# A change to a kernel

A Trainium2 kernel in Tile for eight cores. Each change is traced through the code before it is run; then its result is given, and at the end why.

## The inputs

From the reference program:

~~~python
kernel_name = 'mk_audio_tower_d2_tok_audfeat1024_r4_413e8f'
~~~

The reference program's inputs, by name, type and shape, before any split over the cores:

~~~text
x: bfloat16 [8, 128, 256]
L0_tok_W: bfloat16 [256, 128]
L0_tok_b: bfloat16 [256]
L0_attn_Wq: bfloat16 [256, 256]
L0_attn_Wk: bfloat16 [256, 256]
L0_attn_Wv: bfloat16 [256, 256]
L0_attn_Wo: bfloat16 [256, 256]
L0_attn_bo: bfloat16 [256]
L0_ffn_gate_w: bfloat16 [8, 256]
L0_ffn_gate_b: bfloat16 [8]
L0_ffn_w1: bfloat16 [8, 256, 1024]
L0_ffn_b1: bfloat16 [8, 1024]
L0_ffn_w2: bfloat16 [8, 1024, 256]
L0_ffn_b2: bfloat16 [8, 256]
L1_attn_ln_gamma: bfloat16 [256]
L1_attn_ln_beta: bfloat16 [256]
L1_attn_Wq: bfloat16 [256, 256]
L1_attn_bq: bfloat16 [256]
L1_attn_Wk: bfloat16 [256, 256]
L1_attn_bk: bfloat16 [256]
L1_attn_Wv: bfloat16 [256, 256]
L1_attn_bv: bfloat16 [256]
L1_attn_Wo: bfloat16 [256, 256]
L1_attn_bo: bfloat16 [256]
L1_attn_mu: bfloat16 [1, 1, 1, 1]
L1_ffn_weight: bfloat16 [256, 256]
L1_ffn_bias: bfloat16 [256]
~~~

## The kernel

This version passes the check below.

~~~python
import contextlib
import itertools
import math
import concourse.bass as bass
import concourse.tile as tile
from concourse import mybir
from concourse.kernels.custom_comms.operand import get_peer_info
from concourse.libnrt import ArmIdentity
F32 = mybir.dt.float32
BF = mybir.dt.bfloat16
F16 = mybir.dt.float16
I16 = mybir.dt.int16
I32 = mybir.dt.int32
ACT = mybir.ActivationFunctionType
ALU = mybir.AluOpType
AX = mybir.AxisListType
D = 256
T = 256
H = 16
E = 8
HID = 1024
LIMIT = 60.0
LN_EXP_SET = "natural_log_exp_and_others"
def input_shard_spec():
    return {"x": (("core_a", "core_b", "hbm"), None, None)}
def kernel(tc, ins, outs):
    nc = tc.nc
    groups = [list(range(8))]
    out = outs[0]
    with contextlib.ExitStack() as es:
        cp = es.enter_context(tc.sbuf_pool(name="const", bufs=1))
        wk = es.enter_context(tc.sbuf_pool(name="work", bufs=2))
        pa = es.enter_context(tc.psum_pool(name="pa", bufs=3))
        pn = es.enter_context(tc.psum_pool(name="pn", bufs=2))
        psc = es.enter_context(tc.psum_pool(name="psc", bufs=3))
        def PA(shape, dt=F32, name="pA"):
            return pa.tile(shape, dt, tag="A", name=name)
        def PN(shape, dt=F32, name="pN"):
            return pn.tile(shape, dt, tag="N", name=name)
        def PS(shape, dt=F32, name="pS"):
            return psc.tile(shape, dt, tag="S", name=name)
        kept = {}
        def ct(shape, dt, name):
            if name not in kept:
                kept[name] = cp.tile(shape, dt, name=name)
            return kept[name]
        x_sb = cp.tile([128, T], BF, name="x_sb")
        nc.sync.dma_start(out=x_sb[:], in_=ins["x"][0, :, :])
        tokw = cp.tile([128, 2, 128], BF, name="tokw")
        nc.scalar.dma_start(out=tokw[:], in_=ins["L0_tok_W"][:, :].rearrange("(c p) k -> p c k", p=128))
        raw = {}
        def load_w(nm, eng):
            t = cp.tile([128, 2, D], BF, name="raw_" + nm)
            eng.dma_start(out=t[:], in_=ins[nm][:, :].rearrange("(c p) k -> p c k", p=128))
            raw[nm] = t
        load_w("L0_attn_Wk", nc.sync)
        tokb = cp.tile([1, D], BF, name="tokb")
        nc.scalar.dma_start(out=tokb[:], in_=ins["L0_tok_b"][:].unsqueeze(0))
        load_w("L0_attn_Wq", nc.sync)
        load_w("L0_attn_Wv", nc.sync)
        def load(shape, src, name):
            t = cp.tile(shape, BF, name=name)
            nc.sync.dma_start(out=t[:], in_=src)
            return t
        w1 = []
        w2 = []
        def load_expert(e):
            w1.append(load([128, 2, HID], ins["L0_ffn_w1"][e, :, :].rearrange("(c p) h -> p c h", p=128), f"w1_{e}"))
            w2.append(load([128, 8, D], ins["L0_ffn_w2"][e, :, :].rearrange("(c p) o -> p c o", p=128), f"w2_{e}"))
        load_w("L0_attn_Wo", nc.sync)
        load_expert(0)
        gw = load([8, D], ins["L0_ffn_gate_w"][:, :], "gw")
        b1r = load([64, 128], ins["L0_ffn_b1"][:, :].rearrange("e (c p) -> (e c) p", p=128), "b1r")
        bo0 = load([1, D], ins["L0_attn_bo"][:].unsqueeze(0), "bo0")
        load_expert(1)
        gb = load([128, E], ins["L0_ffn_gate_b"][:].unsqueeze(0).to_broadcast([128, E]), "gb")
        b2 = load([8, D], ins["L0_ffn_b2"][:, :], "b2")
        load_w("L1_attn_Wq", nc.sync)
        load_w("L1_attn_Wk", nc.sync)
        load_expert(2)
        load_w("L1_attn_Wv", nc.sync)
        load_w("L1_attn_Wo", nc.sync)
        load_w("L1_ffn_weight", nc.sync)
        load_expert(3)
        vrows = cp.tile([10, 128], BF, name="vrows")
        for i, nm in enumerate(("L1_attn_ln_gamma", "L1_attn_ln_beta", "L1_attn_bq", "L1_attn_bk", "L1_attn_bv")):
            nc.sync.dma_start(out=vrows[2 * i:2 * i + 2, :], in_=ins[nm][:].rearrange("(c p) -> c p", p=128))
        load_expert(4)
        bo1 = load([1, D], ins["L1_attn_bo"][:].unsqueeze(0), "bo1")
        nmu = load([128, 1], ins["L1_attn_mu"][0, 0, 0, :].unsqueeze(0).to_broadcast([128, 1]), "nmu")
        ffb = load([128, D], ins["L1_ffn_bias"][:].unsqueeze(0).to_broadcast([128, D]), "ffb")
        for e in range(5, E):
            load_expert(e)
        pid = nc.sync.partition_id()
        nc.scalar.preload_act_table_set(LN_EXP_SET)
        idb = cp.tile([128, 128], BF, name="idb")
        nc.gpsimd.memset(idb[:].bitcast(F32), 0.0)
        nc.gpsimd.affine_select(out=idb[:], in_=idb[:], compare_op=ALU.not_equal, fill=1.0, base=0,
                                pattern=[[-1, 128]], channel_multiplier=1)
        idf = cp.tile([128, 128], F32, name="idf")
        nc.gpsimd.tensor_copy(idf[:], idb[:])
        dec = cp.tile([128, T], F32, name="dec")
        nc.vector.memset(dec[:], 0.9)
        eps1 = cp.tile([128, 1], F32, name="eps1")
        nc.vector.memset(eps1[:], 1e-5)
        eps2 = cp.tile([128, 1], F32, name="eps2")
        nc.vector.memset(eps2[:], 1e-11)
        ln05 = cp.tile([128, 1], F32, name="ln05")
        nc.vector.memset(ln05[:], math.log(0.05))
        ones1 = cp.tile([1, 128], BF, name="ones1")
        nc.vector.memset(ones1[:], 1.0)
        twenty = cp.tile([1, 128], BF, name="twenty")
        nc.vector.memset(twenty[:], 20.0)
        def zeros(shape, name, eng):
            t = cp.tile(shape, BF, name=name)
            n = 1
            for s in shape[1:]:
                n *= s
            eng.memset(t[:].bitcast(F32), 0.0)
            return t
        cmask = cp.tile([128, 128], BF, name="cmask")
        nc.gpsimd.memset(cmask[:], 1.0)
        nc.gpsimd.affine_select(out=cmask[:], in_=cmask[:], compare_op=ALU.is_ge, fill=0.0, base=0,
                                pattern=[[1, 128]], channel_multiplier=-1)
        par = cp.tile([128, 2], F32, name="par")
        nc.gpsimd.memset(par[:], 0.0)
        for j in range(4):
            nc.gpsimd.memset(par[32 * j:32 * j + 16, 0:1], 1.0)
        nc.gpsimd.tensor_scalar(par[:, 1:2], par[:, 0:1], -1.0, 1.0, ALU.mult, ALU.add)
        vext = [[cp.tile([128, H, 17], BF, name=f"vext{i}{t}") for t in range(2)] for i in range(2)]
        for i in range(2):
            for t in range(2):
                nc.gpsimd.memset(vext[i][t][:, :, 16:17], 1.0)
        hsel = cp.tile([128, 8], F32, name="hsel")
        nc.gpsimd.memset(hsel[:], 1.0)
        nc.gpsimd.affine_select(out=hsel[:], in_=hsel[:], compare_op=ALU.is_ge, fill=0.0, base=0,
                                pattern=[[-16, 8]], channel_multiplier=1)
        nc.gpsimd.affine_select(out=hsel[:], in_=hsel[:], compare_op=ALU.is_ge, fill=0.0, base=15,
                                pattern=[[16, 8]], channel_multiplier=-1)
        mneg = zeros([128, 4, 128], "mneg", nc.gpsimd)
        nc.gpsimd.affine_select(out=mneg[:], in_=mneg[:], compare_op=ALU.is_ge, fill=-1e30, base=0,
                                pattern=[[0, 4], [-1, 128]], channel_multiplier=1)
        hselb = cp.tile([128, 8], BF, name="hselb")
        nc.gpsimd.tensor_copy(hselb[:], hsel[:])
        ones8 = cp.tile([8, 1], F32, name="ones8")
        nc.gpsimd.memset(ones8[:], 1.0)
        mrow = cp.tile([128, 1], F32, name="mrow")
        nc.gpsimd.tensor_copy(mrow[:], idf[:, 16:17])
        for j in range(1, 4):
            nc.gpsimd.tensor_tensor(mrow[:], mrow[:], idf[:, 32 * j + 16:32 * j + 17], ALU.add)
        ones1f = cp.tile([1, 128], F32, name="ones1f")
        nc.gpsimd.memset(ones1f[:], 1.0)
        x10 = wk.tile([128, 2], F32, name="x10")
        nc.vector.tensor_scalar(x10[:, 0:1], x_sb[:, 0:1], 10.0, None, ALU.mult)
        nc.vector.tensor_scalar(x10[:, 1:2], x_sb[:, T - 1:T], 10.0, None, ALU.mult)
        zf = wk.tile([128, T], F32, name="zf", bufs=1)
        zb = wk.tile([128, T], F32, name="zb", bufs=1)
        nc.vector.tensor_tensor_scan(zf[:], dec[:], x_sb[:], x10[:, 0:1], ALU.mult, ALU.add)
        nc.vector.tensor_tensor_scan(zb[:, ::-1], dec[:], x_sb[:, ::-1], x10[:, 1:2], ALU.mult, ALU.add)
        z = wk.tile([128, T], BF, name="z", bufs=1)
        nc.vector.tensor_tensor(z[:], zf[:], zb[:], ALU.add)
        tokwT = cp.tile([128, D], BF, name="tokwT")
        ps = PA([128, 2, 128], BF)
        for c in range(2):
            turned = nc.tensor.transpose(ps[:, c, :], tokw[:, c, :], idb[:])
        nc.scalar.copy(tokwT[:], ps[:].rearrange("p c k -> p (c k)"))
        def run(gen):
            for _ in gen:
                pass
        def chain(*gens):
            for g in gens:
                yield from g
        def wT(nm, dst, eng, pad=False, scale=None, pool=PS):
            r = raw[nm]
            ps = pool([128, 2, D], BF, name="psw")
            for k in range(2):
                for c in range(2):
                    nc.tensor.transpose(ps[:, k, c * 128:(c + 1) * 128], r[:, c, k * 128:(k + 1) * 128], idb[:])
            if pad:
                d, s = dst[:, :, :, 0:16], ps[:].rearrange("p k (h d) -> p k h d", d=16)
            else:
                d, s = dst[:], ps[:]
            if eng is nc.vector:
                nc.vector.tensor_scalar(d, s, 1.0 if scale is None else scale, None, ALU.mult)
            elif scale is None:
                nc.scalar.copy(d, s)
            else:
                nc.scalar.mul(d, s, scale)
            return dst
        last_evac = [None]
        def evac(eng, dst, src):
            if eng is nc.vector:
                last_evac[0] = nc.vector.tensor_copy(dst, src)
            else:
                last_evac[0] = nc.scalar.copy(dst, src)
        def norm(t, src, e_scale, e_bias, box, dt=BF, lnb=0.0, after=(), after_ln=(), after_xn=()):
            st = wk.tile([128, 6], F32, name=f"st{t}")
            mv = wk.tile([128, 2], F32, name=f"mv{t}")
            with contextlib.ExitStack() as order:
                for i in after:
                    order.enter_context(tc.issue_after(i.ins))
                nc.vector.bn_stats(out=st[:], in_=src)
            box["aggr"] = marks["aggr"] = nc.vector.bn_aggr(out=mv[:], in_=st[:])
            rs = wk.tile([128, 1], F32, name=f"rs{t}")
            rl = wk.tile([128, 1], F32, name=f"rl{t}")
            with contextlib.ExitStack() as order:
                for i in after_ln:
                    order.enter_context(tc.issue_after(i.ins))
                nc.scalar.activation(rl[:], mv[:, 1:2], ACT.Ln, bias=e_bias, scale=e_scale)
            box["rs"] = marks["rs"] = nc.scalar.activation(rs[:], rl[:], ACT.Exp, scale=-0.5, bias=lnb)
            yield
            xn = wk.tile([128, D], dt, name=f"xn{t}_{dt}")
            with contextlib.ExitStack() as order:
                for get in after_xn:
                    order.enter_context(tc.issue_after(get().ins))
                marks["xn"] = nc.vector.tensor_scalar(xn[:], src, mv[:, 0:1], rs[:], ALU.subtract, ALU.mult)
            box["xn"] = xn
            yield
        def flip(xn, dst, eng):
            ps = PS([128, 2, 128], BF, name="psx")
            for c in range(2):
                marks["flip"] = nc.tensor.transpose(ps[:, c, :], xn[:, c * 128:(c + 1) * 128], idb[:])
            evac(eng, dst[:], ps[:])
            return last_evac[0]
        def values(li, t, xT, wv, eng):
            pv = PA([128, D], name="pv")
            for k in range(2):
                nc.tensor.matmul(pv[:], lhsT=xT[:, k, :], rhs=wv[:, k, :], start=(k == 0), stop=(k == 1))
            evac(eng, vext[li][t][:, :, 0:16], pv[:].rearrange("p (h d) -> p h d", d=16))
        def project(li, t, xT, wq, wk_, wv, bq, bk):
            q = ct([128, 2, 128], BF, f"q{li}{t}")
            k2 = [ct([128, 2, 128], BF, f"k{li}{t}{i}") for i in range(2)]
            pk = PA([128, 2, 128], name="pk")
            pq = PA([128, 2, 128], name="pq")
            for ps, w in ((pk, wk_), (pq, wq))[::1 - 2 * li]:
                for c in range(2):
                    for k in range(2):
                        nc.tensor.matmul(ps[:, c, :], lhsT=w[:, k, c * 128:(c + 1) * 128], rhs=xT[:, k, :],
                                         start=(k == 0), stop=(k == 1))
            yield
            if bq is None:
                nc.scalar.copy(q[:], pq[:])
                for pr in range(2):
                    nc.vector.tensor_scalar(k2[pr][:], pk[:], par[:, pr:pr + 1], None, ALU.mult)
            else:
                for c in range(2):
                    nc.scalar.activation(q[:, c, :], pq[:, c, :], ACT.Identity, bias=bq[:, c:c + 1])
                for c in range(2):
                    for pr in range(2):
                        nc.vector.tensor_scalar(k2[pr][:, c, :], pk[:, c, :], bk[:, c:c + 1], par[:, pr:pr + 1], ALU.add, ALU.mult)
            yield
            if (li, t) == (1, 0):
                values(li, t, xT, wv, nc.vector)
                yield
        def score_pair(q, k2, jp, both=None):
            s = [next(both)([128, 4, 128], name="sc") for b in range(2)] if both else \
                [PS([128, 4, 128], name=f"s{b}") for b in range(2)]
            for c in range(2):
                for pr in range(2):
                    for b in range(2):
                        r = 32 * (2 * jp + b)
                        marks["sc"] = nc.tensor.matmul(s[b][:, 2 * c + pr, :], lhsT=k2[pr][r:r + 32, c, :], rhs=q[r:r + 32, c, :],
                                         start=True, stop=True)
            return s, [[2 * (4 * (i // 2) + 2 * jp + b) + i % 2 for i in range(4)] for b in range(2)]
        def score_pair_padded(q, k, jp):
            s = [PS([128, 4, 128], name=f"s{b}") for b in range(2)]
            for g in range(4):
                for b in range(2):
                    r = 32 * (2 * jp + b)
                    nc.tensor.matmul(s[b][:, g, :], lhsT=k[r:r + 32, g, :], rhs=q[r:r + 32, g, :], start=True, stop=True)
            return s, [[4 * g + 2 * jp + b for g in range(4)] for b in range(2)]
        marks = {}
        def after(name):
            return tc.issue_after(marks[name].ins) if name else contextlib.nullcontext()
        class Attend:
            def __init__(self, li, t, num=None):
                self.li, self.t = li, t
                self.num = PN([128, H, 17], name=f"num{t}") if num is None else num
                self.first = True
            def add(self, heads, kt, p):
                for i, hh in enumerate(heads):
                    self.last = nc.tensor.matmul(self.num[:, hh, :], lhsT=p[:, i, :], rhs=vext[self.li][kt][:, hh, :],
                                                 start=self.first, stop=True, skip_group_check=True)
                    self.first = False
        def block0(att, pair, kt, late=nc.gpsimd, hold=0, behind=False):
            done = []
            for jp in range(2):
                with contextlib.ExitStack() as order:
                    if behind:
                        order.enter_context(tc.issue_after(marks["mm"].ins))
                    s, heads = pair(kt, att.t, jp)
                for b in range(2):
                    p = ct([128, 4, 128], BF, f"P{kt}{att.t}{jp}{b}")
                    nc.scalar.activation(p[:], s[b][:], ACT.Exp)
                    if kt == att.t:
                        eng = nc.vector if kt == 0 else late
                        eng.tensor_tensor(p[:], p[:], cmask[:].unsqueeze(1).to_broadcast([128, 4, 128]), ALU.mult)
                    done.append((heads[b], p))
                yield
            for _ in range(hold):
                yield
            for i, (heads, p) in enumerate(done):
                with after("mm" if att.t else None):
                    att.add(heads, kt, p)
                if hold:
                    yield
        def attn_output(t, h, att, wo, bo, hn, eng, pool=PN):
            rr = wk.tile([128, H, 1], F32, name=f"rr{t}")
            aN = wk.tile([128, H, 16], BF, name=f"aN{t}")
            aT = wk.tile([128, 2, 128], BF, name=f"aT{t}")
            nc.vector.reciprocal(rr[:], att.num[:, :, 16:17])
            marks["aN"] = nc.vector.tensor_tensor(aN[:], att.num[:, :, 0:16], rr[:].to_broadcast([128, H, 16]), ALU.mult)
            yield
            po = pool([128, D], name=f"po{t}")
            pt = PS([128, 2, 128], BF, name="paT")
            for c in range(2):
                marks["T"] = nc.tensor.transpose(pt[:, c, :], aN[:].rearrange("p h d -> p (h d)")[:, c * 128:(c + 1) * 128], idb[:])
            with after("stat" if (att.li, t) == (1, 1) else None):
                evac(eng, aT[:], pt[:])
            with after("mm" if (att.li, t) == (0, 1) else None):
                nc.tensor.matmul(po[:], lhsT=ones1[:], rhs=bo[:], start=True, stop=False)
            yield
            for c in range(2):
                marks["wo"] = nc.tensor.matmul(po[:], lhsT=aT[:, c, :], rhs=wo[:, c, :], start=False, stop=(c == 1))
            with after("top" if (att.li, t) == (1, 1) else None):
                nc.vector.tensor_tensor(hn[:], po[:], h[:], ALU.add)
            yield
        wq0 = cp.tile([128, 2, D], BF, name="wq0")
        wk0 = cp.tile([128, 2, D], BF, name="wk0")
        wv0 = cp.tile([128, 2, D], BF, name="wv0")
        wo0 = cp.tile([128, 2, D], BF, name="wo0")
        gwT = cp.tile([128, 2, E], BF, name="gwT")
        b1T = cp.tile([128, 64], F32, name="b1T")
        h0 = [cp.tile([128, D], F32, name=f"h0_{t}") for t in range(2)]
        xT0 = [cp.tile([128, 2, 128], BF, name=f"xT0_{t}") for t in range(2)]
        def enter0(t, box, after=(), after_ln=(), after_xn=()):
            yield from norm(t, ph[t][:], 0.05 * 0.05, eps1[:], box, lnb=ln05[:], after=after, after_ln=after_ln, after_xn=after_xn)
            box["flip"] = flip(box["xn"], xT0[t], nc.vector)
            yield
            yield from project(0, t, xT0[t], wq0, wk0, wv0, None, None)
        def rest0(t):
            values(0, t, xT0[t], wv0, nc.scalar)
            nc.scalar.mul(h0[t][:], ph[t][:], 0.05)
            yield
        def prep_l0():
            ps = PA([128, 2, E], BF)
            for c in range(2):
                nc.tensor.transpose(ps[:, c, :], gw[:, c * 128:(c + 1) * 128], idb[0:8, 0:8])
            nc.vector.tensor_copy(gwT[:], ps[:])
            yield
            ps = PA([128, 64], BF)
            nc.tensor.transpose(ps[:], b1r[:], idb[0:64, 0:64])
            nc.vector.tensor_copy(b1T[:], ps[:])
            yield
        def safe_pairs():
            wqp = cp.tile([128, 2, H, 32], BF, name="wqp")
            wkp = cp.tile([128, 2, H, 32], BF, name="wkp")
            for d, w in ((wqp, wq0), (wkp, wk0)):
                nc.vector.memset(d[:], 0.0)
                nc.vector.tensor_copy(d[:, :, :, 0:16], w[:].rearrange("p k (h d) -> p k h d", d=16))
            wqf = wqp[:].rearrange("p k h r -> p k (h r)")
            wkf = wkp[:].rearrange("p k h r -> p k (h r)")
            qs = [cp.tile([128, 4, 128], BF, name=f"qS{t}") for t in range(2)]
            ks = [cp.tile([128, 4, 128], BF, name=f"kS{t}") for t in range(2)]
            qm = [cp.tile([128, 4, 128], BF, name=f"qM{t}") for t in range(2)]
            for t in range(2):
                for w, d in ((wqf, qs[t]), (wkf, ks[t])):
                    ps = PA([128, 4, 128], name="pS")
                    for g in range(4):
                        for k in range(2):
                            nc.tensor.matmul(ps[:, g, :], lhsT=w[:, k, g * 128:(g + 1) * 128], rhs=xT0[t][:, k, :],
                                             start=(k == 0), stop=(k == 1))
                    if d is qs[t]:
                        nc.scalar.copy(d[:], ps[:])
                    else:
                        nc.vector.tensor_scalar(d[:], ps[:], mrow[:], None, ALU.add)
            for t in range(2):
                m = wk.tile([128, 2, 4, 4], F32, name="m")
                for kt in range(t + 1):
                    for jp in range(2):
                        s = [PS([128, 4, 128], name=f"s{b}") for b in range(2)]
                        for b in range(2):
                            r = 32 * (2 * jp + b)
                            if kt == t:
                                nc.tensor.matmul(s[b][:], lhsT=idb[:], rhs=mneg[:], start=True, stop=True)
                            for g in range(4):
                                nc.tensor.matmul(s[b][:, g, :], lhsT=qs[t][r:r + 32, g, :], rhs=ks[kt][r:r + 32, g, :],
                                                 start=kt != t, stop=True, skip_group_check=True)
                            nc.vector.tensor_reduce(m[:, kt, :, 2 * jp + b], s[b][:], AX.X, ALU.max)
                if t == 1:
                    nc.vector.tensor_tensor(m[:, 0, :, :], m[:, 0, :, :], m[:, 1, :, :], ALU.max)
                msel = cp.tile([128, 4, 4, 32], BF, name=f"msel{t}")
                nc.vector.memset(msel[:], 0.0)
                nc.vector.tensor_scalar(msel[:, :, :, 16], m[:, 0, :, :], -1.0, None, ALU.mult)
                ps = PA([128, 4, 128], name="pM")
                for g in range(4):
                    for k in range(2):
                        nc.tensor.matmul(ps[:, g, :], lhsT=wqf[:, k, g * 128:(g + 1) * 128], rhs=xT0[t][:, k, :],
                                         start=(k == 0), stop=False)
                    nc.tensor.matmul(ps[:, g, :], lhsT=msel[:, g, :, :].rearrange("p j r -> p (j r)"), rhs=idb[:],
                                     start=False, stop=True)
                nc.scalar.copy(qm[t][:], ps[:])
            return lambda kt, t, jp: score_pair_padded(qm[t], ks[kt], jp)
        flag = cp.tile([1, 1], I32, name="flag")
        sqs = []
        def squares():
            for t in range(2):
                for i, nm in ((0, f"q0{t}"), (1, f"k0{t}0"), (1, f"k0{t}1")):
                    sq = wk.tile([128, 2, 128], BF, name="sq", bufs=6)
                    nc.gpsimd.tensor_tensor(sq[:], kept[nm][:], kept[nm][:], ALU.mult)
                    sqs.append((t, i, sq))
            yield
        def bound():
            nrm = wk.tile([8, 2, 2], F32, name="nrm", bufs=1)
            tops = []
            for i in range(2):
                pn_ = (PS if i == 0 else PA)([8, 2, 2, 128], name="pn")
                first = True
                for t in range(2):
                    for sq in [q for u, j, q in sqs if (u, j) == (t, i)]:
                        for c in range(2):
                            marks["pn"] = nc.tensor.matmul(pn_[:, c, t, :], lhsT=hselb[:], rhs=sq[:, c, :], start=first,
                                                           stop=True, skip_group_check=True)
                            first = False
                tops.append(pn_)
            for i in range(2):
                nc.vector.tensor_reduce(nrm[:, i, :], tops[i][:].rearrange("h c t n -> h c (t n)"), AX.X, ALU.max)
                yield
            over = wk.tile([8, 2], F32, name="over", bufs=1)
            nc.gpsimd.tensor_tensor(over[:], nrm[:, 0, :], nrm[:, 1, :], ALU.mult)
            nc.gpsimd.tensor_scalar(over[:], over[:], LIMIT * LIMIT, None, ALU.is_le)
            yield
            pc_ = PS([1, 1], name="pcnt")
            for c in range(2):
                nc.tensor.matmul(pc_[:], lhsT=ones8[:], rhs=over[:, c:c + 1], start=(c == 0), stop=(c == 1))
            yield
            nc.vector.tensor_scalar(flag[:], pc_[:], 15.5, None, ALU.is_lt)
            yield
        xTm = [cp.tile([128, 2, 128], BF, name=f"xTm{t}") for t in range(2)]
        gate = [cp.tile([128, E], F32, name=f"gate{t}") for t in range(2)]
        acc = [cp.tile([128, D], F32, name=f"acc{t}") for t in range(2)]
        h1 = [cp.tile([128, D], F32, name=f"h1_{t}") for t in range(2)]
        def gating(t):
            box = {}
            yield from norm(t, h1[t][:], 1.0, eps1[:], box)
            flip(box["xn"], xTm[t], nc.vector)
            yield
        def gates(t):
            pl = PS([128, E], name="pl")
            for k in range(2):
                nc.tensor.matmul(pl[:], lhsT=xTm[t][:, k, :], rhs=gwT[:, k, :], start=(k == 0), stop=(k == 1))
            yield
            lg = wk.tile([128, E], F32, name=f"lg{t}")
            top = wk.tile([128, 8], F32, name=f"top{t}")
            nm = wk.tile([128, 1], F32, name=f"nm{t}")
            ssum = wk.tile([128, 1], F32, name=f"ssum{t}")
            nc.vector.tensor_tensor(lg[:], pl[:], gb[:], ALU.add)
            nc.vector.max(out=top[:], in_=lg[:])
            nc.vector.tensor_scalar(nm[:], top[:, 0:1], -1.0, None, ALU.mult)
            nc.scalar.activation(gate[t][:], lg[:], ACT.Exp, bias=nm[:], accum_out=ssum[:])
            yield
            nc.vector.reciprocal(ssum[:], ssum[:])
            nc.vector.tensor_scalar(lg[:], lg[:], top[:, 1:2], ssum[:], ALU.is_ge, ALU.mult)
            nc.vector.tensor_tensor(gate[t][:], gate[t][:], lg[:], ALU.mult)
            yield
            gTp = PS([8, 128], name="gTp")
            nc.tensor.transpose(gTp[:], gate[t][:], idf[:])
            gT = wk.tile([8, 128], BF, name=f"gT{t}")
            nc.vector.tensor_copy(gT[:], gTp[:])
            yield
            pb2 = PS([128, D], name="pb2")
            nc.tensor.matmul(pb2[:], lhsT=gT[:], rhs=b2[:], start=True, stop=True)
            nc.vector.tensor_tensor(acc[t][:], pb2[:], h1[t][:], ALU.add)
            yield
        def experts(items, ahead, bg, quiet=0, pace=1):
            def step():
                if i0 >= quiet:
                    for _ in range(pace):
                        next(bg, None)
            def second(e, t, hT):
                py = PA([128, D], name="py")
                for c in range(8):
                    marks["py"] = nc.tensor.matmul(py[:], lhsT=hT[c // 4][:, c % 4, :], rhs=w2[e][:, c, :], start=(c == 0), stop=(c == 7))
                marks["acc"] = nc.vector.scalar_tensor_tensor(acc[t][:], py[:], gate[t][:, e:e + 1], acc[t][:], ALU.mult, ALU.add)
            prev = None
            for i0, (e, t) in enumerate(items):
                hT = [wk.tile([128, 4, 128], BF, name=f"hT{i}") for i in range(2)]
                for i in range(2):
                    phid = PA([128, 4, 128], name="phid")
                    for c4 in range(4):
                        c = 4 * i + c4
                        for k in range(2):
                            marks["mm"] = nc.tensor.matmul(phid[:, c4, :], lhsT=w1[e][:, k, c * 128:(c + 1) * 128], rhs=xTm[t][:, k, :],
                                             start=(k == 0), stop=(k == 1))
                    o = e * 8 + 4 * i
                    if i == 0:
                        for c4 in range(4):
                            nc.scalar.activation(hT[i][:, c4, :], phid[:, c4, :], ACT.Relu, bias=b1T[:, o + c4:o + c4 + 1])
                    else:
                        nc.vector.tensor_tensor(hT[i][:], phid[:], b1T[:, o:o + 4].unsqueeze(2).to_broadcast([128, 4, 128]),
                                                ALU.add)
                        nc.vector.tensor_scalar(hT[i][:], hT[i][:], 0.0, None, ALU.max)
                    step()
                if prev is None:
                    run(ahead)
                else:
                    second(*prev)
                    step()
                prev = (e, t, hT)
            second(*prev)
        wq1 = cp.tile([128, 2, D], BF, name="wq1")
        wk1 = cp.tile([128, 2, D], BF, name="wk1")
        wv1 = cp.tile([128, 2, D], BF, name="wv1")
        wo1 = cp.tile([128, 2, D], BF, name="wo1")
        wf1 = cp.tile([128, 2, D], BF, name="wf1")
        def prep0():
            for nm, w in (("L1_attn_Wo", wo1), ("L1_ffn_weight", wf1)):
                wT(nm, w, nc.scalar)
                yield
        def quant(dst, src, sc, shp, name, scaled=None):
            a = wk.tile(shp, F16, name="qa" + name, bufs=1)
            m = wk.tile(shp, F16, name="qm" + name, bufs=1)
            if scaled is None:
                nc.vector.tensor_scalar(a[:], src, sc, 448.0, ALU.mult, ALU.min)
            else:
                nc.vector.tensor_scalar(a[:], scaled, 448.0, -448.0, ALU.min, ALU.max)
            yield
            nc.vector.tensor_scalar(m[:].bitcast(I16), a[:].bitcast(I16), 0x7C00, None, ALU.bitwise_and)
            yield
            nc.vector.tensor_scalar(m[:], m[:], 2.0 ** -6, 192.0, ALU.max, ALU.mult)
            yield
            if scaled is None:
                nc.vector.scalar_tensor_tensor(a[:], a[:], -448.0, m[:], ALU.max, ALU.add)
            else:
                nc.vector.tensor_tensor(a[:], a[:], m[:], ALU.add)
            yield
            nc.vector.tensor_tensor(dst, a[:], m[:], ALU.subtract)
            yield
        prep = {}
        def prep1():
            vcp = PS([128, 10], BF)
            nc.tensor.transpose(vcp[:], vrows[:], idb[0:10, 0:10])
            vc = cp.tile([128, 10], F32, name="vc")
            nc.vector.tensor_copy(vc[:], vcp[:])
            yield
            yield
            betab = cp.tile([128, 2], BF, name="betab")
            nc.vector.tensor_copy(betab[:], vc[:, 2:4])
            nmuf = cp.tile([128, 1], F32, name="nmuf")
            nc.vector.tensor_scalar(nmuf[:], nmu[:], -1.0, None, ALU.mult)
            prep["nmuf"] = nmuf
            yield
            yield
            pc = PS([128, 3, 2], name="pc")
            for i, w in enumerate((wq1, wk1, wv1)):
                for c in range(2):
                    for k in range(2):
                        nc.tensor.matmul(pc[:, i, c:c + 1], lhsT=w[:, k, c * 128:(c + 1) * 128], rhs=betab[:, k:k + 1],
                                         start=(k == 0), stop=(k == 1))
            bcol = cp.tile([128, 3, 2], F32, name="bcol")
            nc.vector.tensor_tensor(bcol[:], pc[:], vc[:, 4:10].rearrange("p (i c) -> p i c", c=2), ALU.add)
            nc.vector.tensor_scalar(bcol[:, 0, :], bcol[:, 0, :], 0.25, None, ALU.mult)
            prep["bcol"] = bcol
            bk1 = cp.tile([128, 2], F32, name="bk1")
            nc.vector.tensor_scalar(bk1[:], bcol[:, 1, :], par[:, 1:2], None, ALU.mult)
            prep["bk1"] = bk1
            yield
            vbb = cp.tile([128, 2], BF, name="vbb")
            nc.vector.tensor_copy(vbb[:], bcol[:, 2, :])
            yield
            yield
            pr = PS([1, D], name="pr")
            for c in range(2):
                nc.tensor.matmul(pr[:], lhsT=vbb[:, c:c + 1], rhs=wo1[:, c, :], start=(c == 0), stop=(c == 1))
            bo1b = cp.tile([1, D], BF, name="bo1b")
            nc.vector.tensor_tensor(bo1b[:], pr[:], bo1[:], ALU.add)
            prep["bo1"] = bo1b
            yield
            for k in range(2):
                nc.gpsimd.tensor_scalar(wq1[:, k, :], wq1[:, k, :], vc[:, k:k + 1], 0.25, ALU.mult, ALU.mult)
                nc.gpsimd.tensor_scalar(wk1[:, k, :], wk1[:, k, :], vc[:, k:k + 1], 1.0, ALU.mult, ALU.mult)
                nc.gpsimd.tensor_scalar(wv1[:, k, :], wv1[:, k, :], vc[:, k:k + 1], 1.0, ALU.mult, ALU.mult)
            yield
        def prep2():
            wf = raw["L1_ffn_weight"]
            am = wk.tile([128, 1], F32, name="am")
            with after("acc"):
                nc.vector.tensor_reduce(am[:], wf[:], AX.XY, ALU.max, apply_absolute_value=True)
            yield
            yield
            pt = PS([128, 128], name="pt")
            nc.tensor.matmul(pt[:], lhsT=am[:].to_broadcast([128, 128]), rhs=idf[:], start=True, stop=True)
            wscb = cp.tile([128, 2], F32, name="wscb")
            nc.vector.tensor_reduce(wscb[:, 0:1], pt[:], AX.X, ALU.max)
            nc.vector.tensor_scalar(wscb[:, 0:1], wscb[:, 0:1], 1e-12, None, ALU.max)
            nc.vector.reciprocal(wscb[:, 0:1], wscb[:, 0:1])
            yield
            nc.vector.tensor_scalar(wscb[:, 0:1], wscb[:, 0:1], 448.0, 448.0, ALU.mult, ALU.min)
            nc.vector.reciprocal(wscb[:, 1:2], wscb[:, 0:1])
            prep["wscb"] = wscb
            yield
            wfT = cp.tile([128, 2, D], BF, name="wfT")
            yield from quant(wfT[:], wf1[:], wscb[:, 0:1], [128, 2, D], "w")
            prep["wfT"] = wfT
            yield
        def enter1(t):
            box = {}
            yield from norm(t, acc[t][:], 1.0 + 1e-6, eps2[:], box)
            xT = ct([128, 2, 128], BF, f"xT1_{t}")
            flip(box["xn"], xT, nc.vector)
            yield
            bcol = prep["bcol"]
            yield from project(1, t, xT, wq1, wk1, wv1, bcol[:, 0, :], bcol[:, 1, :])
        units = {}
        exp_rings = itertools.cycle((PS, PA, PN, PS, PA, PS, PA, PN))
        def block1(kt, t, sg=None, eng=None):
            p = ct([128, 4, 4, 128], BF, f"P{kt}{t}_1")
            for jp in range(2):
                s, heads = score_pair(kept[f"q1{t}"], [kept[f"k1{kt}{i}"] for i in range(2)], jp, both=exp_rings if kt + t else None)
                for b in range(2):
                    u = 2 * jp + b
                    nc.scalar.activation(p[:, u, :, :], s[b][:], ACT.Exp)
                    units[(kt, t, jp, b)] = (heads[b], p[:, u, :, :])
                    if sg is not None:
                        eng.tensor_tensor(p[:, u, :, :], p[:, u, :, :], sg[:, u, :, :], ALU.mult)
                    if kt + t and (kt, t, jp) != (1, 1, 1):
                        sc = ct([128, 2 if kt * t else 4, 4, 128], F16, f"sc{kt}{t}")
                        nc.vector.tensor_scalar(sc[:, u, :, :], s[b][:], prep["nmuf"][:], None, ALU.add)
                    yield
        def sigmoid1(kt, t, jps=(0, 1), mul=True, early=False):
            for jp in jps:
                s, heads = score_pair(kept[f"q1{t}"], [kept[f"k1{kt}{i}"] for i in range(2)], jp)
                if early:
                    yield
                for b in range(2):
                    if mul:
                        sg = wk.tile([128, 4, 128], BF, name="sg")[:]
                    else:
                        sg = ct([128, 4, 4, 128], BF, f"sg{kt}{t}")[:, 2 * jp + b, :, :]
                    units["last"] = nc.scalar.activation(sg, s[b][:], ACT.Sigmoid, bias=prep["nmuf"][:])
                    if mul:
                        p = units[(kt, t, jp, b)][1]
                        marks["mul"] = nc.vector.tensor_tensor(p, p, sg, ALU.mult)
                    yield
        def sigmoids(kt, t, a, eng):
            p, sc = kept[f"P{kt}{t}_1"][:, a:a + 2, :, :], kept[f"sc{kt}{t}"][:, a:a + 2, :, :]
            sg = sc.bitcast(BF)
            nc.scalar.activation(sg, sc, ACT.Sigmoid)
            marks["mul"] = eng.tensor_tensor(p, p, sg, ALU.mult)
        wT("L0_attn_Wk", wk0, nc.scalar)
        ph = [PN([128, D], name=f"ph{t}") for t in range(2)]
        for t in range(2):
            with tc.issue_after(turned.ins):
                nc.tensor.matmul(ph[t][:], lhsT=twenty[:], rhs=tokb[:], start=True, stop=False)
        for t in range(2):
            nc.tensor.matmul(ph[t][:], lhsT=z[:, t * 128:(t + 1) * 128], rhs=tokwT[:], start=False, stop=True)
        wT("L0_attn_Wq", wq0, nc.vector, scale=0.25)
        boxes = [{}, {}]
        ent = enter0(0, boxes[0])
        next(ent)
        ent1 = enter0(1, boxes[1], [boxes[0]["aggr"]], [boxes[0]["rs"]], [lambda: boxes[0]["flip"]])
        next(ent1)
        with tc.issue_after(boxes[0]["rs"].ins):
            wT("L0_attn_Wv", wv0, nc.scalar)
        wT("L0_attn_Wo", wo0, nc.vector)
        run(ent)
        def trunk(safe):
            if safe:
                pair = safe_pairs()
            else:
                pair = lambda kt, t, jp: score_pair(kept[f"q0{t}"], [kept[f"k0{kt}{i}"] for i in range(2)], jp)
            att = [None, None]
            att[0] = Attend(0, 0)
            first = block0(att[0], pair, 0)
            next(first)
            if not safe:
                run(rest0(0))
                with after("sc"):
                    run(prep_l0())
            next(first)
            ao = attn_output(0, h0[0], att[0], wo0, bo0, h1[0], nc.vector)
            run(first)
            next(ao)
            if not safe:
                next(ent1)
                next(ent1)
                with tc.issue_after(att[0].last.ins):
                    next(ent1)
            next(ao)
            if not safe:
                with tc.issue_after(last_evac[0].ins):
                    run(ent1)
                with after("T"):
                    wT("L1_attn_Wq", wq1, nc.scalar, pool=PN)
            run(ao)
            if not safe:
                with after("wo"):
                    run(rest0(1))
            att[1] = Attend(0, 1)
            fill = block0(att[1], pair, 0)
            gt = gating(0)
            next(gt)
            with after("wo"), after("rs"):
                next(fill)
            if not safe:
                with after("wo"), after("aggr"):
                    wT("L1_attn_Wk", wk1, nc.vector, pool=PA)
            next(gt)
            run(gt)
            if not safe:
                with after("wo"), tc.issue_after(last_evac[0].ins):
                    wT("L1_attn_Wv", wv1, nc.vector, pool=PA)
            def back0():
                yield from fill
                yield from block0(att[1], pair, 1, nc.vector if safe else nc.gpsimd, 2, True)
                yield from attn_output(1, h0[1], att[1], wo0, bo0, h1[1], nc.vector)
                yield from gating(1)
                yield from gates(1)
                if not safe:
                    yield from squares()
                    yield from prep0()
                    yield from prep1()
            def back1():
                for _ in enter1(0):
                    yield
                    yield
                other = iter(()) if safe else prep2()
                for _ in sigmoid1(0, 0, mul=False):
                    next(other, None)
                    yield
                    next(other, None)
                yield from other
                with tc.issue_after(units["last"].ins):
                    nc.scalar.preload_act_table_set(LN_EXP_SET)
            bg = back0()
            ahead = gates(0)
            for _ in range(3):
                next(ahead)
            experts([(e, 0) for e in range(E)], ahead, bg, 1, 1)
            run(bg)
            bg = back1()
            experts([(e, 1) for e in range(E)], (), bg, 0, 1)
            run(bg)
            own = block1(0, 0, kept["sg00"], nc.vector if safe else nc.gpsimd)
            with after("py"):
                next(own)
            ent = enter1(1)
            next(ent)
            other = iter(()) if safe else bound()
            with after("aggr"), after("py"):
                next(other, None)
            with after("rs"), after("py" if safe else "pn"):
                run(own)
            next(ent)
            next(ent)
            with tc.issue_after(last_evac[0].ins):
                next(other, None)
            run(ent)
            next(other, None)
            run(block1(0, 1))
            rest = block1(1, 0)
            next(rest)
            with after("sc"):
                run(other)
            run(rest)
            run(block1(1, 1))
        att1 = [None, None]
        def add1(kt, t):
            if att1[t] is None:
                att1[t] = Attend(1, t)
            for jp in range(2):
                for b in range(2):
                    heads, p = units[(kt, t, jp, b)]
                    att1[t].add(heads, kt, p)
        trunk(False)
        unsafe = nc.values_load(flag[:], engines=[mybir.EngineType.PE, mybir.EngineType.Activation, mybir.EngineType.DVE],
                                min_val=0, max_val=1, skip_runtime_bounds_check_because="a comparison yields 0 or 1")
        with tc.If(unsafe > 0):
            trunk(True)
        h3 = [cp.tile([128, D], F32, name=f"h3_{t}") for t in range(2)]
        xs = [cp.tile([128, D], F32, name=f"xs{t}") for t in range(2)]
        ams = [None, None]
        def leave1(t):
            yield from attn_output(t, acc[t], att1[t], wo1, prep["bo1"], h3[t], nc.vector)
            st = wk.tile([128, 6], F32, name=f"st{t}")
            mv = wk.tile([128, 2], F32, name=f"mv{t}")
            rs = wk.tile([128, 1], F32, name=f"rs{t}")
            rl = wk.tile([128, 1], F32, name=f"rl{t}")
            ctr = wk.tile([128, D], F32, name=f"ctr{t}", bufs=1)
            am = wk.tile([128, 1], F32, name=f"am{t}", bufs=1)
            with tc.issue_after(marks["aN"].ins):
                nc.vector.bn_stats(out=st[:], in_=h3[t][:])
            marks["stat"] = nc.vector.bn_aggr(out=mv[:], in_=st[:])
            nc.vector.tensor_scalar(ctr[:], h3[t][:], mv[:, 0:1], None, ALU.subtract)
            marks["top"] = nc.vector.tensor_reduce(am[:], ctr[:], AX.X, ALU.max, apply_absolute_value=True)
            yield "stats"
            with tc.issue_after(units["last"].ins):
                nc.scalar.activation(rl[:], mv[:, 1:2], ACT.Ln, bias=eps1[:])
            nc.scalar.activation(rs[:], rl[:], ACT.Exp, scale=-0.5)
            nc.vector.tensor_scalar(am[:], am[:], rs[:], 1.0 if t == 0 else ams[0][:], ALU.mult, ALU.max)
            ams[t] = am
            nc.gpsimd.tensor_scalar(xs[t][:], ctr[:], rs[:], 448.0, ALU.mult, ALU.mult)
        late = sigmoid1(1, 1, (1,), early=True)
        next(late)
        sigmoids(1, 0, 0, nc.vector)
        with after("mul"):
            values(1, 1, kept["xT1_1"], wv1, nc.vector)
        sigmoids(1, 0, 2, nc.vector)
        add1(0, 0)
        add1(1, 0)
        sigmoids(0, 1, 0, nc.gpsimd)
        sigmoids(0, 1, 2, nc.vector)
        lv0 = leave1(0)
        next(lv0)
        next(lv0)
        sigmoids(1, 1, 0, nc.vector)
        run(late)
        with after("mul"):
            next(lv0)
        with tc.issue_after(marks["wo"].ins):
            add1(0, 1)
        add1(1, 1)
        with tc.issue_after(units["last"].ins):
            nc.scalar.preload_act_table_set(LN_EXP_SET)
        lv1 = leave1(1)
        next(lv1)
        run(lv0)
        run(lv1)
        pam = PS([128, 128], name="pam")
        with tc.issue_after(marks["wo"].ins):
            marks["pam"] = nc.tensor.matmul(pam[:], lhsT=ams[1][:].to_broadcast([128, 128]), rhs=idf[:],
                                            start=True, stop=True)
        a2 = cp.tile([128, 1], F32, name="a2")
        marks["a2"] = nc.vector.tensor_reduce(a2[:], pam[:], AX.X, ALU.max)
        every = cp.tile([128, 8], F32, name="every")
        with tc.collective(replica_groups=groups, shared_outs=[every[:]], sems=1) as cc:
            (recv,) = cc.sems
            inc = cc.remote_dma_broadcast_einops(every[:], a2[:], remote_sem=recv, repeat="R p f -> S p (R f)")
            cc.wait_inc(recv, inc, acquire=[every[:]])
        rb = [cp.tile([128, D], F32, name=f"rb{t}") for t in range(2)]
        for t in range(2):
            nc.gpsimd.tensor_tensor(rb[t][:], h3[t][:], ffb[:], ALU.add)
        xT4 = [wk.tile([128, 2, 128], F32, name=f"xT4_{t}", bufs=1) for t in range(2)]
        for t in range(2):
            ps = PS([128, 2, 128], F32, name="psx")
            with tc.issue_after(marks["pam"].ins):
              for c in range(2):
                nc.tensor.transpose(ps[:, c, :], xs[t][:, c * 128:(c + 1) * 128], idf[:])
            if t == 0:
                with tc.issue_after(marks["a2"].ins):
                    nc.vector.tensor_copy(xT4[t][:], ps[:])
            else:
                nc.scalar.copy(xT4[t][:], ps[:])
        sx = cp.tile([128, 3], F32, name="sx")
        nc.vector.tensor_reduce(sx[:, 0:1], every[:], AX.X, ALU.max)
        nc.vector.reciprocal(sx[:, 1:2], sx[:, 0:1])
        wscb, wfT = prep["wscb"], prep["wfT"]
        nc.gpsimd.tensor_scalar(sx[:, 2:3], sx[:, 0:1], 1.0 / 448.0, wscb[:, 1:2], ALU.mult, ALU.mult)
        pieces = [(0, 0, 64), (0, 64, 128), (1, 0, 128)]
        xq = [wk.tile([128, 2, b - a], BF, name=f"xq{i}", bufs=1) for i, (t, a, b) in enumerate(pieces)]
        xc = [wk.tile([128, 2, b - a], F16, name=f"xc{i}", bufs=1) for i, (t, a, b) in enumerate(pieces)]
        run(quant(xq[0][:], xT4[0][:, :, 0:64], sx[:, 1:2], [128, 2, 64], "x0"))
        for i, (t, a, b) in list(enumerate(pieces))[1:]:
            nc.scalar.mul(xc[i][:], xT4[t][:, :, a:b], sx[:, 1:2])
            run(quant(xq[i][:], None, None, [128, 2, b - a], f"x{i}", scaled=xc[i][:]))
        mine = [cp.tile([128, D], BF, name=f"mine{i}") for i in range(len(pieces))]
        allo = [w1[i][:].rearrange("p c h -> p (c h)").rearrange("p (r d) -> p r d", d=D) for i in range(len(pieces))]
        for i, (t, a, b) in enumerate(pieces):
            pf = PA([128, D], name="pf")
            for k in range(2):
                nc.tensor.matmul(pf[a:b, :], lhsT=xq[i][:, k, :], rhs=wfT[:, k, :], start=(k == 0), stop=(k == 1))
            nc.vector.scalar_tensor_tensor(mine[i][a:b, :], pf[a:b, :], sx[a:b, 2:3], rb[t][a:b, :], ALU.mult, ALU.add)
        n = len(pieces)
        with tc.collective(replica_groups=groups, shared_outs=allo, sems=2 * n) as cc:
            core = {a.logical: a for a in (ArmIdentity(k, n=128) for k in range(128))}
            for arm in tc.SwitchCoreId([mybir.EngineType.Pool], n=128):
                rank = arm.logical % 8
                first = arm.logical - rank
                peer = get_peer_info(arm.pa, core[first].pa)
                for i, (t, a, b) in enumerate(pieces):
                    cc.remote_dma(allo[i][a:b, rank, :], mine[i][a:b, :], remote_sem=cc.sems[i], pid=peer.peer_pid,
                                  routing_id=peer.peer_routing_id, dma_engine_mask=peer.peer_dma_mask,
                                  local_sem=cc.sems[n + i])
                    cc.wait_inc(cc.sems[n + i], peer.peer_dma_mask.bit_count(), acquire=[allo[i]],
                                acquire_for_writing=[mine[i][:]], block_collective=i == n - 1)
                if rank == 0:
                    for i in range(n):
                        inc = sum(get_peer_info(core[first + r].pa, arm.pa).peer_dma_mask.bit_count()
                                  for r in range(8))
                        cc.wait_inc(cc.sems[i], inc, acquire=[allo[i]])
        with tc.If(pid == 0):
            for i, (t, a, b) in enumerate(pieces):
                nc.sync.dma_start(out=out[:, t * 128 + a:t * 128 + b, :].rearrange("b p d -> p b d"), in_=allo[i][a:b])
~~~

## The check

Each version is built for the chip and then run in the instruction-level simulator with its race detector on. The run must end, and the outputs must be finite and agree with the reference within bounds. A version can fail by a data race, a semaphore race, a deadlock, NaN or inf, wrong values, a read of memory that it has not written, or a refusal by the build. The simulator fills memory that was never written with NaN and refuses most reads of bytes that still belong to an earlier tile. Tile gives a tile its slot at its first write; tiles of one tag take their slots in the order in which the code first writes them, while other ready work may be reordered; a deadlock over slots is found when the kernel is built. The race detector takes semaphore waits and drains, with what follows from them, as order. Queue order serves between TensorE's matmuls and transposes, except in the row-tile case below; on another engine it does not order a compute instruction's write after an earlier compute instruction's read, whatever the distance. It also counts as data races, when nothing orders them, two engines on one PSUM bank and 32-partition quadrant, reads included; two matmuls from different row tiles of one tiling mode into one bank and quadrant; and two Pool instructions in which different Q7 cores both read or both write the same 16 partitions, the cores being counted from each operand's start partition. A wait on an engine's compute instruction covers its earlier compute instructions. Most reads of SBUF or PSUM bytes last written under another tensor's name are refused, padding included.

## Change 1, to the kernel above

~~~diff
--- before.py
+++ after.py
@@ -156,7 +156,7 @@
         zf = wk.tile([128, T], F32, name="zf", bufs=1)
         zb = wk.tile([128, T], F32, name="zb", bufs=1)
         nc.vector.tensor_tensor_scan(zf[:], dec[:], x_sb[:], x10[:, 0:1], ALU.mult, ALU.add)
-        nc.vector.tensor_tensor_scan(zb[:, ::-1], dec[:], x_sb[:, ::-1], x10[:, 1:2], ALU.mult, ALU.add)
+        nc.gpsimd.tensor_tensor_scan(zb[:, ::-1], dec[:], x_sb[:, ::-1], x10[:, 1:2], ALU.mult, ALU.add)
         z = wk.tile([128, T], BF, name="z", bufs=1)
         nc.vector.tensor_tensor(z[:], zf[:], zb[:], ALU.add)
         tokwT = cp.tile([128, D], BF, name="tokwT")
~~~

### Trace

1. One hunk, one line. The backward scan that fills `zb` moves from `nc.vector` to `nc.gpsimd`. It touches SBUF tiles `zb` [128, 256] F32 (tag `zb`, bufs=1), `dec` F32, `x_sb` BF, and `x10[:, 1:2]` F32. No PSUM bank, pool tag, shape or explicit semaphore changes.

2. Does each input have a writer before the read? `x_sb` comes from `nc.sync.dma_start(out=x_sb[:], ...)`. `dec` comes from `nc.vector.memset(dec[:], 0.9)`. `x10[:, 1:2]` comes from `nc.vector.tensor_scalar(x10[:, 1:2], x_sb[:, T - 1:T], 10.0, ...)`. All three stand above the scan under the same names. The last two were same-engine edges and are now Vector to Pool edges. They are tile accesses outside any critical section, so the framework generates their waits. This closes.

3. Does the consumer wait? `nc.vector.tensor_tensor(z[:], zf[:], zb[:], ALU.add)` reads all 256 columns of `zb`. The Pool write to `zb` is recorded as its producer, so a Pool to Vector wait is generated. `zf` stays on Vector. `z` then feeds `lhsT=z[:, t * 128:(t + 1) * 128]` for t=0 (columns 0..127) and t=1 (128..255), unchanged.

4. Reversed traversal: element 0 of the scan is column 255, with state 0.9*10*x[255] + x[255] = 10*x[255]. The next is column 254, with 0.9*state + x[254]; a middle trip at column 128 uses the state of column 129; the last is column 0. Source and destination both use `::-1`, while `dec` is the constant 0.9, so its direction does not matter. Step -1 stays within each partition, and the columns are exactly 0..255. Nothing is out of bounds.

5. Can the Q7 cores race on neighbouring Pool instructions? The operands start at partition 0 with 128 rows, so core k owns rows 16k..16k+15. The nearby Pool instructions include `memset(ones1f[:], 1.0)` on one row, the `mrow` additions on 128 rows, and `hselb`. None touches `zb`, `dec`, `x_sb` or `x10`. The scan runs along the free dimension, so no core needs another's rows. This likely closes without a race.

6. Is a later overwrite exposed? `zf` and `zb` are each allocated once with `bufs=1`. `x10` belongs to `work` with bufs=2 and is also allocated once under its tag. `dec` and `x_sb` have no later writer. No slot is reused by a later tile of the same tag, and the space total is unchanged.

7. Could moving the scan form a cycle? Pool work ahead of it (identity, masks, `vext`, `mneg`, `mrow`) depends on memsets or on Pool results, none on `z`. The `issue_after` anchors start with `turned`, a TensorE transpose of `tokw` and `idb`; it does not need `z`. The Vector add waits for Pool, and Pool waits for the small Vector producers ahead of that add. The wait graph is acyclic.

8. Is the operand set legal on Pool? Everything is SBUF; the ban in the Trainium skill's PSUM page is therefore not met. Both stream inputs start at partition 0, as does the pointer scalar, so the equal-start rule the Trainium skill's VectorE page gives for `tensor_tensor_scan` also holds. Mixed BF and F32 operands already occur on Pool, as in `tensor_copy(idf[:], idb[:])`. The remaining question is whether Pool has the scan opcode at all. The Trainium skill does not say: its GPSIMD page describes a software dispatcher by opcode, with neither a listing nor a refusal for scan. The printed lines show no rejection, though this remains an open legality risk.

9. Do the values change? The same multiply and add recur with an F32 output, and `z` is rounded to BF afterwards. A small difference in Pool arithmetic would be covered by that rounding, as decay 0.9 does not amplify errors. No non-finite source appears.

10. Ordering, initialization, capacity and arithmetic all close. The riskiest new access is the Vector read of `zb` after the Pool write, closed by the generated cross-engine wait on `tensor_tensor(z[:], zf[:], zb[:], ALU.add)`. The one fault that could come first is a build refusal of a scan on Pool, which no traced line establishes. The forecast leans to a pass, with that doubt kept.

Verdict before the run: it passes the check (chance of passing: 60 in 100).

### Result

The version was refused by the build.

~~~text
ValueError: I-253: Engine Pool is invalid for TensorScalarPtr instruction. Must be DVE. A tensor_tensor_scan runs only on the Vector engine (DVE), and the compiler refuses the program. Use nc.vector.tensor_tensor_scan
~~~

## Trying a fix

Step 8 left this open: whether Pool takes a scan. I-253 answers it: `nc.gpsimd.tensor_tensor_scan` becomes a TensorScalarPtr instruction valid only on DVE. Keeping `zb` on Pool needs the recurrence written in Pool operations the kernel already builds, `tensor_copy`, `tensor_scalar` and `tensor_tensor`.

~~~diff
--- before.py
+++ after.py
@@ -157,5 +157,10 @@
         zb = wk.tile([128, T], F32, name="zb", bufs=1)
         nc.vector.tensor_tensor_scan(zf[:], dec[:], x_sb[:], x10[:, 0:1], ALU.mult, ALU.add)
-        nc.gpsimd.tensor_tensor_scan(zb[:, ::-1], dec[:], x_sb[:, ::-1], x10[:, 1:2], ALU.mult, ALU.add)
+        zs = wk.tile([128, T], F32, name="zs", bufs=1)
+        nc.gpsimd.tensor_copy(zb[:, 0:T - 1], x_sb[:, 0:T - 1])
+        nc.gpsimd.tensor_copy(zb[:, T - 1:T], x10[:, 1:2])
+        for hop in (1, 2, 4, 8, 16, 32, 64, 128):
+            nc.gpsimd.tensor_scalar(zs[:, 0:T - hop], zb[:, hop:T], 0.9 ** hop, None, ALU.mult)
+            nc.gpsimd.tensor_tensor(zb[:, 0:T - hop], zb[:, 0:T - hop], zs[:, 0:T - hop], ALU.add)
         z = wk.tile([128, T], BF, name="z", bufs=1)
         nc.vector.tensor_tensor(z[:], zf[:], zb[:], ALU.add)
~~~

Column 255 starts at 10*x[255], the others at x. Eight doubling hops, 1 to 128, cover all 256 columns, each shifted read staged in `zs` before `zb` is updated, so the sums equal the scan's apart from rounding. `zs` adds 1 KiB per partition. All Pool operands start at partition 0 and Tile orders the reuse. The remaining risk is a flipped BF rounding of `z` reaching the expert choice or quantization; it looks small. Chance of passing: 88 in 100.

The patched version passed the check.

The run confirms that the build accepts the copy, multiply and add chain on Pool and that the outputs agree within the bounds; the patched version was not run on a chip. The patch cures the fault for the check and keeps `zb` on Pool. It gives up the single scan: 18 Pool instructions and the tile `zs` replace it, with a different rounding order. The forward scan already stands on Vector and needs no mending.

## Why change 1 failed

The deciding rule comes from the build's message: a `tensor_tensor_scan` is accepted only on the Vector engine. The operands, shapes, dtypes and reversed step are the same as in the passing kernel. What protected that kernel was only that both scans, into `zf` and `zb`, were issued through `nc.vector`.

On a chip. The build refuses this version, so no program exists and nothing reaches a chip.

The trace in hindsight. Step 8 asked the right question, found nothing printed against a scan on Pool and left it open. Step 10 then leaned to a pass. The conversion `tensor_copy(idf[:], idb[:])` shows mixed dtypes for a copy and says nothing about a scan.

Two printed facts called for more doubt, though neither is proof. The Trainium skill's VectorE page names `tensor_tensor_scan` among the instructions whose SBUF start partitions the back end compares, and both scans of the passing kernel are on `nc.vector`. The build's message is what settles the question.

Step 9 claimed that rounding `z` to BF would cover a small difference in Pool arithmetic. The refused version never ran, and rounding guarantees no such thing. The patched version computes the sums in another order and stayed within the bounds, which shows that this check tolerates that order and no more.

To carry over. When a change moves an instruction to another engine, establish first that this engine accepts that instruction, before tracing waits and values. A `tensor_tensor_scan` must stay on Vector; to compute its recurrence on Pool, write it in operations that Pool accepts.
